# A change to a kernel

A Trainium2 kernel in raw Bass. Each change is traced through the code before it is run; then its result is given, and at the end why.

## The kernel

This version passes the check below. Parts that the changes do not touch are left out, as marked.

~~~python
from contextlib import ExitStack
import concourse.bass as bass
from concourse import mybir
ALU = mybir.AluOpType
ACT = mybir.ActivationFunctionType
F32 = mybir.dt.float32
F32R = mybir.dt.float32r
U32 = mybir.dt.uint32
AX_X = mybir.AxisListType.X
P = 128
LN_EPS = 1e-05
RMS_EPS = 1.1920929e-07
# ... lines 13 to 15 left out
N_GROUP = 4
BIG = 1e30
def adaln_block_kernel(nc, x, W_qkv, b_qkv, W_o, b_o, gate_w, gate_bias, w_gate, w_up, w_down,
                       sh_gate, sh_up, sh_down, an_gate, an_up, an_down, cond, wmod, out):
    NB, S, D = x.shape
    KT = S // P
    HD = W_o.shape[1]
    DH = 64
    PAIRS = HD // P
    E, _, EI = w_gate.shape
    L, _, AI = an_gate.shape
    ET = E * EI // P
    AT = L * AI // P
    WT = ET + AT
    FT = WT + 1
    SW = S + P
    CH = 512
    NCH = NB * S // CH
    TPC = CH // P
# ... lines 35 to 37 left out
    mod_dram = nc.dram_tensor("mod_rows", (NB, 2 * D), F32, kind="Internal").ap()
    with ExitStack() as ctx:
        memory = ctx
        def sb(name, shape, dt=F32):
            return memory.enter_context(nc.sbuf_tensor(name, shape, dt))
        def pb(name):
            return ctx.enter_context(nc.psum_tensor(name, [P, 512], F32))
        def sem(name):
            return ctx.enter_context(nc.semaphore(name))
        ident = sb("ident", [P, P])
        ones = sb("ones", [P, P])
# ... lines 49 to 54 left out
        wqk_hi = sb("wqk_hi", [P, 2, PAIRS, P], F32R)
        wqk_lo = sb("wqk_lo", [P, 2, PAIRS, P], F32R)
        wv_hi = sb("wv_hi", [P, HD], F32R)
        wv_lo = sb("wv_lo", [P, HD], F32R)
        woT_hi = sb("woT_hi", [P, PAIRS, D], F32R)
# ... lines 60 to 66 stand in the diff
        wgu_hi = sb("wgu_hi", [P, 2, FT, P], F32R)
        wgu_lo = sb("wgu_lo", [P, 2, FT, P], F32R)
        wd_hi = sb("wd_hi", [P, FT, D], F32R)
        wd_lo = sb("wd_lo", [P, FT, D], F32R)
        gwT_hi = sb("gwT_hi", [P, E], F32R)
        gwT_lo = sb("gwT_lo", [P, E], F32R)
        modT = sb("modT", [P, 6, NB])
        mod_tmp = sb("mod_tmp", [P, 2, NB])
        gaT = sb("gaT", [P, NB])
# ... lines 76 to 108 stand in the diff
        bnst2 = sb("bnst2", [P, TPC, 6])
# ... lines 110 to 116 stand in the diff
        sel = sb("sel", [P, TPC, E])
        dup = sb("dup", [P, TPC * N_GROUP, E // N_GROUP])
        masked = sb("masked", [P, TPC, E])
        gtop = sb("gtop", [P, 6, TPC, N_GROUP])
        ge4 = sb("ge4", [P, TPC, N_GROUP, N_GROUP])
        gt4 = sb("gt4", [P, TPC, N_GROUP, N_GROUP])
        top8 = sb("top8", [P, TPC, 8])
# ... lines 124 to 133 stand in the diff
        hid_hi = sb("hid_hi", [P, 3, CH], F32R)
        hid_lo = sb("hid_lo", [P, 3, CH], F32R)
        yT = sb("yT", [P, CH])
        banks = [pb(f"bank{i}") for i in range(8)]
        pQK, pS, pZ, pO, pM = banks[0:2], banks[2:4], banks[4], banks[5], banks[6:8]
        x_first = sem("x_first")
        x_loaded = sem("x_loaded")
        w_loaded = sem("w_loaded")
        mod_loaded = sem("mod_loaded")
# ... lines 143 to 148 stand in the diff
        pro_step = sem("pro_step")
        mod_rows_made = sem("mod_rows_made")
# ... lines 151 to 156 stand in the diff
        mod_rows_in = [sem(f"mod_rows_in{i}") for i in range(2)]
        norm_step = sem("norm_step")
        pow_done = sem("pow_done")
        hmod_step = sem("hmod_step")
# ... lines 161 to 170 left out
        vn_done = sem("vn_done")
        v_ps = sem("v_ps")
        v_done = sem("v_done")
# ... lines 174 to 179 left out
        x_added = sem("x_added")
# ... lines 181 to 184 left out
        hT_hi_done = sem("hT_hi_done")
        hT_lo_done = sem("hT_lo_done")
# ... lines 187 to 198 left out
        hid_lo_done = sem("hid_lo_done")
        down_done = sem("down_done")
        yT_done = sem("yT_done")
# ... lines 202 to 229 stand in the diff
        PIECES = FT // PIECE
        assert PIECES * PIECE == FT
# ... lines 232 to 243 stand in the diff
            body(0, 0)
            body(1, 1)
            with eng.Fori(1, NB // 2 - 1) as i:
# ... lines 247 to 250 left out
        def is_first(b):
            return isinstance(b, int) and b == 0
        def is_last(b):
            return isinstance(b, int) and b == last_b
# ... lines 255 to 271 left out
        def ffn_pool(pool):
            pool.wait_ge(x_added, NB)
            def rstd_of(c):
                pool.wait_ge(ln_step, c * LN_STEPS + 9)
# ... lines 276 to 282 stand in the diff
                    pool.wait_ge(down_done, T - 2)
                pool.tensor_tensor(hid_lo[:, t % 3], hid[:, t % 3], hid_hi[:, t % 3].bitcast(F32),
                                   ALU.subtract).then_inc(hid_lo_done, 1)
            rstd_of(0)
            input_low(0, 0)
            def chunk(c, par):
# ... lines 289 to 296 left out
        def ffn_tensor(pe):
            pe.wait_ge(x_added, NB)
            pe.wait_ge(raw_lo, RAW_LOTS * PIECES)
# ... lines 300 to 304 left out
            def logits(c, par):
                pe.wait_ge(hT_lo_done, c + 1)
# ... lines 307 to 315 left out
            def gate_up(T, t, par, q):
                for w, (dst, free, done) in enumerate(((pG[q], silu_done, g_ps), (pU[q], au_done, u_ps))):
                    if not below(T, 2):
                        pe.wait_ge(free, T - 1)
                    three(pe, dst[:], wgu_hi[:, w, t, :], wgu_lo[:, w, t, :], hT_hi[:, par], hT_lo[:, par]).then_inc(done, 1)
# ... lines 321 to 328 left out
            def down(T, t, c):
# ... lines 330 to 333 left out
                three(pe, pY[:], wd_hi[0:K, t, :], wd_lo[0:K, t, :], hid_hi[0:K, t % 3], hid_lo[0:K, t % 3],
                      start=(t == 0), stop=(t == FT - 1)).then_inc(down_done, 1)
# ... lines 336 to 345 left out
            def chunk(c, par):
# ... lines 347 to 368 left out
            for t in (FT - 3, FT - 2, FT - 1):
                down((NCH - 1) * FT + t, t, NCH - 1)
            pe.wait_ge(y_done, NCH - 1)
            result_transposes(NCH - 1)
        def ffn_scalar(act):
# ... lines 374 to 380 stand in the diff
            def weights_in(c, par):
                act.wait_ge(cwT_ps, c + 1)
                act.activation(cwT[:, par, :], pX[0:2 * RW, :], ACT.Copy).then_inc(cwT_done, 1)
# ... lines 384 to 388 left out
            def hidden_high(T, t):
# ... lines 390 to 392 left out
                act.activation(hid_hi[:, t % 3], hid[:, t % 3], ACT.Copy).then_inc(hid_hi_done, 1)
            def result_out(c):
                act.wait_ge(down_done, c * FT + FT)
# ... lines 396 to 402 left out
            def chunk(c, par):
# ... lines 404 to 423 left out
        def ffn_vector(dve):
            def layer_norm(c, part):
# ... lines 426 to 431 left out
                if part == 1:
# ... lines 433 to 436 left out
                    dve.tensor_scalar(var_eps2[:], mv2[:, :, 1], LN_EPS, None, ALU.add).then_inc(ln_step, 1)
                if part >= 2:
                    dve.wait_ge(pow2_done, c + 1)
                    for k in range(part * 2 - 4, part * 2 - 2):
                        dve.tensor_scalar(xhat2[:, k, :], xt(k), mv2[:, k, 0:1], rstd2[:, k:k + 1],
                                          ALU.subtract, ALU.mult).then_inc(ln_step, 1)
            def input_out(c):
                dve.wait_ge(xT_ps, c + 1)
                for s in range(SPC):
                    toks = slice(s * S, (s + 1) * S)
                    dve.tensor_scalar(hT[:, toks], pX[:, toks], modT[:, 4, bass.ds(c * SPC + s, 1)],
                                      modT[:, 3, bass.ds(c * SPC + s, 1)], ALU.mult, ALU.add).then_inc(hT_done, 1)
            def route(c, part):
# ... lines 450 to 453 left out
                four = [P, TPC, N_GROUP, N_GROUP]
# ... lines 455 to 458 left out
                scale = wsum[:, 1].rearrange("p (k a) -> p k a", a=1).broadcast_to([P, TPC, E])
# ... lines 460 to 516 left out
            def hidden(T, t, q):
                dve.wait_ge(silu_done, T + 1)
                dve.wait_ge(u_ps, T + 1)
                dve.tensor_tensor(prod_sb[:, q], pU[q][:], act_sb[:, q], ALU.mult).then_inc(au_done, 1)
            def weigh(T, t, q, c):
# ... lines 522 to 527 left out
                dve.wait_ge(c_ps, c * WT + (t + 1))
                dve.tensor_tensor(hid[:, t % 3], pC[t % 2][:], prod_sb[:, q], ALU.mult).then_inc(hid_done, 1)
            def residual_out(c):
                dve.wait_ge(yT_ps, c + 1)
                t = x_all[:, bass.ds(c * TPC, TPC), :]
                dve.tensor_tensor(t, pX[:].rearrange("p (k d) -> p k d", k=TPC), t, ALU.add).then_inc(y_done, 1)
            dve.wait_ge(x_added, NB)
# ... lines 535 to 539 left out
            def chunk(c, par):
# ... lines 541 to 554 left out
                    weigh(T, t, q, c)
            each_chunk(dve, chunk)
            residual_out(NCH - 1)
# ... lines 558 to 573 stand in the diff
            dve.tensor_tensor(gwT_lo[:], t[:, 0:E], gwT_hi[:].bitcast(F32), ALU.subtract).then_inc(pro_ev, 1)
            t = bank()
            dve.tensor_scalar(mod_rows[:, 0:D], t[0:NB, D:2 * D], 1.0, None, ALU.add).then_inc(mod_rows_made, 1)
# ... lines 577 to 585 stand in the diff
                then(dve.scalar_tensor_tensor(out=mod_tmp[:, 0], in0=g, scalar=-1.0, in1=g, op0=ALU.mult, op1=ALU.max))
# ... lines 587 to 633 stand in the diff
            def mod_rows_load(b, par):
# ... lines 635 to 645 stand in the diff
                for k in range(2):
                    sp.wait_ge(hmod_step, i * 4 + (2 * k - 2))
                    mod_rows_load(i * 2 + k, k)
            out_v = out.rearrange("b (k p) d -> p (b k) d", p=P)
            with sp.Fori(0, NCH) as c:
                sp.wait_ge(y_done, c + 1)
                sp.dma_start(out_v[:, bass.ds(c * TPC, TPC), :], x_all[:, bass.ds(c * TPC, TPC), :]).then_inc(y_stored, 16)
            sp.wait_ge(y_stored, 16 * NCH)
        @block.gpsimd
        def _(pool):
            pool.memset(ones[:], 1.0).then_inc(consts_made, 1)
            pool.memset(ident[:], 0.0).then_inc(pick_made, 1)
            pool.memset(causal[:], 0.0).then_inc(pick_made, 1)
            pool.memset(half_pow[:], -0.5).then_inc(consts_made, 1)
            pool.memset(earlier[:], 1.0).then_inc(pick_made, 1)
            pool.wait_ge(pick_made, 3)
            pool.affine_select(out=ident[:], in_=ident[:], compare_op=ALU.not_equal, fill=1.0, base=0,
                               pattern=[[-1, P]], channel_multiplier=1).then_inc(consts_made, 1)
            pool.affine_select(out=causal[:, 0:S], in_=causal[:, 0:S], compare_op=ALU.is_ge, fill=BIG, base=0,
                               pattern=[[1, S]], channel_multiplier=-1)
            pool.affine_select(out=causal[:, S:SW], in_=causal[:, S:SW], compare_op=ALU.is_ge, fill=BIG, base=0,
                               pattern=[[1, P]], channel_multiplier=-1).then_inc(consts_made, 1)
            pool.affine_select(out=earlier[:], in_=earlier[:], compare_op=ALU.is_ge, fill=0.0, base=-1,
# ... lines 669 to 675 stand in the diff
            def modulate(b, par):
                pool.wait_ge(norm_step, b * NORM_STEPS + 7)
                pool.wait_ge(mod_rows_in[par], b * 8 + (16 - 8 * par))
                m = mod_bc[:, par, :].rearrange("p (a k d) -> p a k d", a=2, k=1)
                pool.tensor_tensor(hmul[:], xhat[:, 0:KT, :], m[:, 0].broadcast_to([P, KT, D]), ALU.mult).then_inc(hmod_step, 1)
                pool.wait_ge(hmod_step, b * 2 + 1)
                pool.tensor_tensor(hmod[:], hmul[:], m[:, 1].broadcast_to([P, KT, D]), ALU.add).then_inc(hmod_step, 1)
            def rrms_of(b, par):
                pool.wait_ge(norm_step, b * NORM_STEPS + 10)
                pool.tensor_tensor(rrms[:], ms_eps[:], half_pow[:, 0:KT], ALU.pow).then_inc(pow_done, 1)
            def scale_v(g, j, par, v_need):
                pool.wait_ge(rz_done, g + 1)
                pool.wait_ge(v_done, v_need)
                if not (isinstance(g, int) and g < 2):
# ... lines 690 to 701 stand in the diff
                v = pick[:, t0:t0 + nt, :].rearrange("p t (w n) -> p t w n", w=per)
                for part in range(2):
                    pool.affine_select(out=v, in_=v, compare_op=ALU.not_equal, fill=1.0, base=-first - part * RW,
                                       pattern=[[-per, nt], [-1, per], [0, P // per]],
                                       channel_multiplier=1).then_inc(pick_made, 1)
                    pool.wait_ge(pick_made, 5 + 2 * n + part)
            def split_low(n):
                raw, hi, lo = raw_piece(n)
                pool.wait_ge(raw_hi, n + 1)
                pool.tensor_tensor(lo, raw, hi.bitcast(F32), ALU.subtract).then_inc(raw_lo, 1)
            def sequence(b, par):
                for j in range(PAIRS):
# ... lines 714 to 717 left out
                    if not is_last(b):
                        if j == 0:
                            rstd_of(b + 1, 1 - par)
                        if j == 1:
# ... lines 722 to 729 stand in the diff
        def three(pe, dst, lhs_hi, lhs_lo, rhs_hi, rhs_lo, start=True, stop=True):
            pe.matmul(dst, lhs_hi, rhs_hi, start=start, stop=False)
            pe.matmul(dst, lhs_hi, rhs_lo, start=False, stop=False)
            return pe.matmul(dst, lhs_lo, rhs_hi, start=False, stop=stop)
# ... lines 734 to 744 stand in the diff
            pe.transpose(bank()[:, 0:E], gw_rows, ident[0:E, 0:E]).then_inc(pro_pe, 1)
            pe.wait_ge(pro_ev, 1)
            t = bank()
            pe.matmul(t[0:NB, 0:2 * D], scT, wmod_sb[:, 0:2 * D], start=True, stop=True).then_inc(pro_pe, 1)
            t = bank()
# ... lines 750 to 755 stand in the diff
                    t = bank()
                    for k in range(4):
                        ins = pe.transpose(t[:, k * P:(k + 1) * P], wq_rows[:, jj + k, c, :], ident[:])
                    ins.then_inc(pro_pe, 1)
            for jj in range(0, PAIRS, 4):
                t = bank()
# ... lines 762 to 771 stand in the diff
                ins = pe.transpose(pM[1][:, k * P:(k + 1) * P], normed[:, k, :], ident[:])
            ins.then_inc(nT_ps, 1)
        def values(pe, b, par, chunk):
            half, k = chunk // 2, chunk % 2
# ... lines 776 to 788 stand in the diff
        def project(pe, g, j, par):
            if not (isinstance(g, int) and g < 2):
                pe.wait_ge(qk_lo_done, g - 1)
            for w in range(2):
                ins = three(pe, pQK[j % 2][:, w * S:(w + 1) * S], wqk_hi[:, w, j, :], wqk_lo[:, w, j, :],
                            nT_hi[:, par], nT_lo[:, par])
            ins.then_inc(qk_ps, 1)
        def scores(pe, g, j):
            pe.wait_ge(qk_lo_done, g + 1)
            for h in range(2):
# ... lines 799 to 802 left out
                for k in range(KT):
                    keys = slice(k * P, (k + 1) * P)
                    dst = t[:, 0:S] if k == 0 else t[:, S:SW]
# ... lines 806 to 808 left out
        def attend(pe, g, j):
            pe.wait_ge(e_done, g * 2 + 2)
            pe.wait_ge(vn_done, g + 1)
            if not (isinstance(g, int) and g == 0):
                pe.wait_ge(z_lo_done, g)
            for k in range(KT):
                for h in range(2):
                    src = s_sb[:, (2 * j + h) % 4, :]
# ... lines 817 to 819 left out
        def project_out(pe, g, j, b):
            pe.wait_ge(z_lo_done, g + 1)
            if j == 0 and not is_first(b):
                pe.wait_ge(att_done, b)
            three(pe, pO[:, 0:S], woT_hi[:, j, :], woT_lo[:, j, :], zT_hi[:, j % 2], zT_lo[:, j % 2],
# ... lines 825 to 831 stand in the diff
        @block.tensor
# ... lines 833 to 854 stand in the diff
                    elif not is_last(b):
                        project(pe, g + 2, j + 2 - PAIRS, 1 - par)
# ... lines 857 to 867 left out
            project_out(pe, NB * PAIRS - 1, PAIRS - 1, last_b)
            transpose_att(pe, last_b)
            ffn_tensor(pe)
        @block.scalar
# ... lines 872 to 877 stand in the diff
            def qk_high(g, j):
                act.wait_ge(qk_ps, g + 1)
                if not (isinstance(g, int) and g < 2):
                    act.wait_ge(s_ps, g * 2 - 2)
                act.activation(qk_hi[:, j % 2, 0], pQK[j % 2][:, 0:S], ACT.Identity, bias=nbq[:, j:j + 1])
                act.activation(qk_hi[:, j % 2, 1], pQK[j % 2][:, S:2 * S], ACT.Identity,
                               bias=bqkv[:, j, 1:2]).then_inc(qk_hi_done, 1)
            def exponentials(g, j):
                if not (isinstance(g, int) and g < 2):
                    act.wait_ge(rz_done, g - 1)
                for h in range(2):
                    act.wait_ge(s_masked, g * 2 + (h + 1))
                    n = (2 * j + h) % 4
                    for k in range(KT):
                        cols = slice(0, S) if k == 0 else slice(S, SW)
                        ins = act.activation(s_sb[:, n, cols], s_sb[:, n, cols], ACT.Exp, bias=smin[:, n, k:k + 1],
                                             scale=-1.0, accum_out=zsum[:, j % 2, k, h:h + 1])
                    ins.then_inc(e_done, 1)
            def z_high(g, j):
                act.wait_ge(z_ps, g + 1)
                if not (isinstance(g, int) and g < 2):
                    act.wait_ge(o_ps, g - 1)
                act.activation(zT_hi[:, j % 2], pZ[:, 0:S], ACT.Copy).then_inc(z_hi_done, 1)
            def split_high(n):
                raw, hi, _ = raw_piece(n)
                act.wait_ge(raw_loaded, 48 * (n // PIECES + 1))
                act.activation(hi, raw, ACT.Copy).then_inc(raw_hi, 1)
            normed_hi(0, 0)
            act.wait_ge(nbq_made, 1)
            act.wait_ge(bias_loaded, 48)
            qk_high(0, 0)
            qk_high(1, 1)
            def sequence(b, par):
                for j in range(PAIRS):
# ... lines 912 to 919 left out
                    for n in raw_pieces(g):
                        split_high(n)
            each_sequence(act, sequence)
            z_high(NB * PAIRS - 1, PAIRS - 1)
# ... lines 924 to 930 stand in the diff
                def xt(k):
                    return x_all[:, bass.ds(tiles[k], 1), :].rearrange("p a d -> p (a d)")
                if stage_no == 0:
                    for k in range(KT):
                        dve.bn_stats(bnst[:, k, :], xt(k)).then_inc(norm_step, 1)
                    wait_apart(dve, norm_step, base + 2, 4)
                    for k in range(KT):
                        dve.bn_aggr(mv[:, k, :], bnst[:, k, :]).then_inc(norm_step, 1)
                    dve.wait_ge(norm_step, base + 4)
                    dve.tensor_scalar(var_eps[:, 0:KT], mv[:, 0:KT, 1], LN_EPS, None, ALU.add).then_inc(norm_step, 1)
                if stage_no == 1:
                    dve.wait_ge(pow_done, b * 2 + 1)
                    for k in range(KT):
                        dve.tensor_scalar(xhat[:, k, :], xt(k), mv[:, k, 0:1], rstd[:, k:k + 1],
                                          ALU.subtract, ALU.mult).then_inc(norm_step, 1)
# ... lines 946 to 952 stand in the diff
                if stage_no == 3:
                    dve.wait_ge(pow_done, b * 2 + 2)
                    for k in range(KT):
                        dve.tensor_scalar(normed[:, k, :], hmod[:, k, :], rrms[:, k:k + 1], None,
                                          ALU.mult).then_inc(norm_step, 1)
            def normed_lo(b, par):
                dve.wait_ge(nT_hi_done, b + 1)
                dve.tensor_tensor(nT_lo[:, par], pM[1][:, 0:S], nT_hi[:, par].bitcast(F32), ALU.subtract).then_inc(nT_lo_done, 1)
# ... lines 961 to 968 stand in the diff
                for w in range(2):
                    ins = dve.scalar_tensor_tensor(out=qk_lo[:, j % 2, w], in0=pQK[j % 2][:, w * S:(w + 1) * S],
                                                   scalar=bias[w], in1=qk_hi[:, j % 2, w].bitcast(F32),
                                                   op0=ALU.add, op1=ALU.subtract)
                ins.then_inc(qk_lo_done, 1)
            def z_low(g, j):
                dve.wait_ge(z_hi_done, g + 1)
                dve.tensor_tensor(zT_lo[:, j % 2], pZ[:, 0:S], zT_hi[:, j % 2].bitcast(F32),
                                  ALU.subtract).then_inc(z_lo_done, 1)
            def sums(g, j):
                dve.wait_ge(e_done, g * 2 + 2)
                dve.reciprocal(rz[:, j % 2], zsum[:, j % 2]).then_inc(rz_done, 1)
            def mask_and_min(g, j, heads):
                for h in heads:
# ... lines 983 to 986 left out
                    for k in range(KT):
                        cols = slice(0, S) if k == 0 else slice(S, SW)
# ... lines 989 to 991 left out
            def att_out(b):
                dve.wait_ge(o_ps, b * PAIRS + PAIRS)
                dve.tensor_scalar(attT[:], pO[:, 0:S], bo_col[:, 0:1], gaT[:, bass.ds(b, 1)], ALU.add, ALU.mult).then_inc(att_done, 1)
            def residual(b):
# ... lines 996 to 1009 stand in the diff
                    if j:
                        sums(g - 1, j - 1)
                    elif not is_first(b):
                        sums(g - 1, PAIRS - 1)
                    mask_and_min(g, j, (0,))
                    if j >= 2 or not is_first(b):
                        z_low(g - 2, j)
                    mask_and_min(g, j, (1,))
                    if j == 2 and not is_first(b):
# ... lines 1019 to 1034 stand in the diff
            z_low(NB * PAIRS - 1, PAIRS - 1)
            att_out(last_b)
            residual(last_b)
# ... lines 1038 to 1058 left out
~~~

## The check

Each version is built for the chip and then run in the instruction-level simulator with its race detector on. The run must end, and the outputs must be finite and agree with the reference within bounds. A version can fail by a data race, a semaphore race, a deadlock, NaN or inf, wrong values, a read of memory that it has not written, or a refusal by the build. The simulator fills memory that was never written with NaN and refuses most reads of bytes that still belong to an earlier tile. The race detector takes semaphore waits and drains, with what follows from them, as order. Queue order serves between TensorE's matmuls and transposes, except in the row-tile case below; on another engine it does not order a compute instruction's write after an earlier compute instruction's read, whatever the distance. It also counts as data races, when nothing orders them, two engines on one PSUM bank and 32-partition quadrant, reads included; two matmuls from different row tiles of one tiling mode into one bank and quadrant; and two Pool instructions in which different Q7 cores both read or both write the same 16 partitions, the cores being counted from each operand's start partition. A wait on an engine's compute instruction covers its earlier compute instructions. Most reads of SBUF or PSUM bytes last written under another tensor's name are refused, padding included.

## Change 1, to the kernel above

~~~diff
--- before.py
+++ after.py
@@ -60,7 +60,6 @@
         woT_lo = sb("woT_lo", [P, PAIRS, D], F32R)
         bqkv = sb("bqkv", [P, PAIRS, 3])
         nbq = sb("nbq", [P, PAIRS])
-        bv_diag = sb("bv_diag", [P, 2, P])
         bv_rows = sb("bv_rows", [P, HD])
         bo_col = sb("bo_col", [P, 1])
         bias_row = sb("bias_row", [P, E])
@@ -76,33 +75,7 @@
         gbT = sb("gbT", [P, NB])
         x_all = sb("x_all", [P, NB * KT, D])
         memory = ExitStack()
-        bnst = sb("bnst", [P, TPC, 6])
-        mv = sb("mv", [P, TPC, 2])
-        var_eps = sb("var_eps", [P, TPC])
-        rstd = sb("rstd", [P, TPC])
-        sumsq = sb("sumsq", [P, KT])
-        ms_eps = sb("ms_eps", [P, KT])
-        rrms = sb("rrms", [P, KT])
-        sq_junk = sb("sq_junk", [P, KT, D])
-        xhat = sb("xhat", [P, TPC, D])
-        hmod = sb("hmod", [P, KT, D])
-        hmul = sb("hmul", [P, KT, D])
-        normed = sb("normed", [P, KT, D])
-        mod_bc = sb("mod_bc", [P, 2, 2 * D])
-        nT_hi = sb("nT_hi", [P, 2, S], F32R)
-        nT_lo = sb("nT_lo", [P, 2, S], F32R)
-        qk_hi = sb("qk_hi", [P, 2, 2, S], F32R)
-        qk_lo = sb("qk_lo", [P, 2, 2, S], F32R)
-        v_sb = sb("v_sb", [P, 2, KT, HD])
-        vn = sb("vn", [P, 2, KT, P])
-        s_sb = sb("s_sb", [P, 4, SW])
-        smin = sb("smin", [P, 4, KT])
-        zsum = sb("zsum", [P, 2, KT, 2])
-        rz = sb("rz", [P, 2, KT, 2])
-        zT_hi = sb("zT_hi", [P, 2, S], F32R)
-        zT_lo = sb("zT_lo", [P, 2, S], F32R)
-        stage = sb("stage", [P, FT * P])
-        attT = sb("attT", [P, S])
+        stage = sb("stage", [P, 2, FT * P])
         memory.close()
         memory = ctx
         mv2 = sb("mv2", [P, TPC, 2])
@@ -110,7 +83,6 @@
         var_eps2 = sb("var_eps2", [P, TPC])
         rstd2 = sb("rstd2", [P, TPC])
         xhat2 = sb("xhat2", [P, TPC, D])
-        hT = sb("hT", [P, CH])
         hT_hi = sb("hT_hi", [P, 2, CH], F32R)
         hT_lo = sb("hT_lo", [P, 2, CH], F32R)
         sig = sb("sig", [P, TPC, E])
@@ -124,10 +96,39 @@
         idx8 = sb("idx8", [P, TPC, 8], U32)
         idxf = sb("idxf", [P, TPC, TOP_K])
         chosen = sb("chosen", [P, TPC, TOP_K, E])
+        hT = chosen[:].rearrange("p k i e -> p (k i e)")[:, 0:CH]
         cw = sb("cw", [P, TPC, RW])
         wsum = sb("wsum", [P, 2, TPC])
         cw_parts = sb("cw_parts", [P, TPC, 2 * RW], F32R)
         cwT = sb("cwT", [2 * RW, 2, CH], F32R)
+        memory = ExitStack()
+        bnst = sb("bnst", [P, TPC, 6])
+        mv = sb("mv", [P, TPC, 2])
+        var_eps = sb("var_eps", [P, TPC])
+        rstd = sb("rstd", [P, TPC])
+        sumsq = sb("sumsq", [P, KT])
+        ms_eps = sb("ms_eps", [P, KT])
+        rrms = sb("rrms", [P, KT])
+        xhat = sb("xhat", [P, KT, D])
+        hmod = sb("hmod", [P, KT, D])
+        hmul = sb("hmul", [P, KT, D])
+        normed = sb("normed", [P, KT, D])
+        mod_bc = sb("mod_bc", [P, 2, 2 * D])
+        nT_hi = sb("nT_hi", [P, 2, S], F32R)
+        nT_lo = sb("nT_lo", [P, 2, S], F32R)
+        qk_hi = sb("qk_hi", [P, 2, 2, S], F32R)
+        qk_lo = sb("qk_lo", [P, 2, 2, S], F32R)
+        v_sb = sb("v_sb", [P, KT, HD])
+        vn = sb("vn", [P, 2, KT, P])
+        s_sb = sb("s_sb", [P, 4, SW])
+        smin = sb("smin", [P, 4, KT])
+        zsum = sb("zsum", [P, 2, KT, 2])
+        rz = sb("rz", [P, 2, KT, 2])
+        zT_hi = sb("zT_hi", [P, 2, S], F32R)
+        zT_lo = sb("zT_lo", [P, 2, S], F32R)
+        attT = sb("attT", [P, S])
+        memory.close()
+        memory = ctx
         act_sb = sb("act_sb", [P, 2, CH])
         prod_sb = sb("prod_sb", [P, 2, CH])
         hid = sb("hid", [P, 3, CH])
@@ -143,6 +144,7 @@
         bias_loaded = sem("bias_loaded")
         consts_made = sem("consts_made")
         pick_made = sem("pick_made")
+        padding_made = sem("padding_made")
         silu_c_done = sem("silu_c_done")
         pro_pe = sem("pro_pe")
         pro_ev = sem("pro_ev")
@@ -151,6 +153,8 @@
         nbq_made = sem("nbq_made")
         bv_diag_made = sem("bv_diag_made")
         mod_stored = sem("mod_stored")
+        bv_rows_made = sem("bv_rows_made")
+        w_hi_done = sem("w_hi_done")
         raw_loaded = sem("raw_loaded")
         raw_hi = sem("raw_hi")
         raw_lo = sem("raw_lo")
@@ -202,28 +206,31 @@
         yT_ps = sem("yT_ps")
         y_done = sem("y_done")
         y_stored = sem("y_stored")
-        wq_rows = v_sb[:].rearrange("p a k n -> p (a k n)")[:, 0:PAIRS * 3 * P].rearrange(
-            "p (j c i) -> p j c i", j=PAIRS, c=3)
-        wo_rows = v_sb[:].rearrange("p a k n -> p (a k n)")[:, PAIRS * 3 * P:PAIRS * 4 * P]
-        wmod_sb = stage[:, 0:6 * D]
-        c_sb = stage[0:NB, 6 * D:7 * D]
-        sc_sb = stage[0:NB, 7 * D:8 * D]
-        gw_rows = stage[0:E, 8 * D:9 * D]
-        scT = stage[:, 9 * D:9 * D + NB]
-        mod_rows = stage[0:NB, 10 * D:12 * D]
-        stage_gu = stage[:].rearrange("p (t n) -> p t n", n=P)
+        rows = stage[:].rearrange("p a n -> p (a n)")
+        wq_rows = rows[:, 0:PAIRS * 3 * P].rearrange("p (j c i) -> p j c i", j=PAIRS, c=3)
+        wo_rows = rows[:, PAIRS * 3 * P:PAIRS * 4 * P]
+        scratch = s_sb[:].rearrange("p a s -> p (a s)")
+        wmod_sb = scratch[:, 0:6 * D]
+        c_sb = scratch[0:NB, 6 * D:7 * D]
+        sc_sb = scratch[0:NB, 7 * D:8 * D]
+        gw_rows = scratch[0:E, 8 * D:9 * D]
+        scT = scratch[:, 9 * D:9 * D + NB]
+        mod_rows = scratch[0:NB, 10 * D:12 * D]
+        bv_diag = vn[:].rearrange("p a k n -> p (a k) n")
         def raw_lot(n):
+            raw = stage[:, n % 2]
             if n < 2:
                 w, a, s = ((w_gate, an_gate, sh_gate), (w_up, an_up, sh_up))[n]
                 return [
-                    (stage[:, 0:ET * P].rearrange("p (e i) -> p e i", i=EI), w.rearrange("e h i -> h e i")),
-                    (stage[:, ET * P:WT * P].rearrange("p (l i) -> p l i", i=AI), a.rearrange("l h i -> h l i")),
-                    (stage[:, WT * P:WT * P + EI], s),
+                    (raw[:, 0:ET * P].rearrange("p (e i) -> p e i", i=EI), w.rearrange("e h i -> h e i")),
+                    (raw[:, ET * P:WT * P].rearrange("p (l i) -> p l i", i=AI), a.rearrange("l h i -> h l i")),
+                    (raw[:, WT * P:WT * P + EI], s),
                 ]
+            raw = raw.rearrange("p (t n) -> p t n", n=P)
             return [
-                (stage_gu[:, 0:ET, :], w_down.rearrange("(t e) i h -> (e i) t h", e=P // EI)),
-                (stage_gu[:, ET:WT, :], an_down.rearrange("(t l) i h -> (l i) t h", l=P // AI)),
-                (stage_gu[0:EI, WT, :], sh_down),
+                (raw[:, 0:ET, :], w_down.rearrange("(t e) i h -> (e i) t h", e=P // EI)),
+                (raw[:, ET:WT, :], an_down.rearrange("(t l) i h -> (l i) t h", l=P // AI)),
+                (raw[0:EI, WT, :], sh_down),
             ]
         RAW_LOTS = 3
         PIECE = 3
@@ -232,12 +239,13 @@
         def raw_piece(n):
             lot, tiles = n // PIECES, slice(n % PIECES * PIECE, (n % PIECES + 1) * PIECE)
             hi, lo = (wd_hi[:], wd_lo[:]) if lot == 2 else (wgu_hi[:, lot], wgu_lo[:, lot])
-            return stage_gu[:, tiles, :], hi[:, tiles, :], lo[:, tiles, :]
+            raw = stage[:, lot % 2].rearrange("p (t n) -> p t n", n=P)
+            return raw[:, tiles, :], hi[:, tiles, :], lo[:, tiles, :]
         def raw_pieces(g):
-            if not isinstance(g, int):
+            two = RAW_LOTS * PIECES - 2 * PAIRS
+            if not isinstance(g, int) or not 0 <= g < 2 * PAIRS:
                 return ()
-            lot, k = g // 5, g % 5
-            return range(lot * PIECES + 2 * k, lot * PIECES + min(2 * k + 2, PIECES)) if lot < RAW_LOTS else ()
+            return (g,) if g < 2 * PAIRS - two else (2 * g - (2 * PAIRS - two), 2 * g - (2 * PAIRS - two) + 1)
         block = ctx.enter_context(nc.Block())
         last_b = NB - 1
         def each_sequence(eng, body):
@@ -276,7 +284,7 @@
                 pool.tensor_tensor(rstd2[:], var_eps2[:], half_pow[:], ALU.pow).then_inc(pow2_done, 1)
             def input_low(c, par):
                 pool.wait_ge(hT_hi_done, c + 1)
-                pool.tensor_tensor(hT_lo[:, par], hT[:], hT_hi[:, par].bitcast(F32), ALU.subtract).then_inc(hT_lo_done, 1)
+                pool.tensor_tensor(hT_lo[:, par], hT, hT_hi[:, par].bitcast(F32), ALU.subtract).then_inc(hT_lo_done, 1)
             def hidden_low(T, t):
                 pool.wait_ge(hid_hi_done, T + 1)
                 if not below(T, 3):
@@ -374,7 +382,7 @@
             act.wait_ge(x_added, NB)
             def input_high(c, par):
                 act.wait_ge(hT_done, c * 2 + 2)
-                act.activation(hT_hi[:, par], hT[:], ACT.Copy).then_inc(hT_hi_done, 1)
+                act.activation(hT_hi[:, par], hT, ACT.Copy).then_inc(hT_hi_done, 1)
             def scores_out(c):
                 act.wait_ge(logit_ps, c + 1)
                 act.activation(sig[:], pX[:, 0:TPC * E].rearrange("p (k e) -> p k e", k=TPC), ACT.Sigmoid).then_inc(sig_done, 1)
@@ -558,16 +566,39 @@
         ROUTE_AT = [0, 5, 10, 16, 18, 20, 22, 28, 32]
         ROUTE_PARTS = len(ROUTE_AT) - 1
         LARGEST = 17
-        def prologue_dve(dve):
+        W_BANKS = PAIRS
+        def attention_weights(n):
+            jj = n // 3 * 4 if n < 6 else (n - 6) * 4
+            what = n % 3 if n < 6 else 3
+            if what < 2:
+                parts = wqk_hi[:, what, jj:jj + 4, :], wqk_lo[:, what, jj:jj + 4, :]
+            elif what == 2:
+                return wv_hi[:, jj * P:(jj + 4) * P], wv_lo[:, jj * P:(jj + 4) * P], 1.0
+            else:
+                parts = woT_hi[:, jj:jj + 4, :], woT_lo[:, jj:jj + 4, :]
+            hi, lo = (w.rearrange("p j n -> p (j n)") for w in parts)
+            return hi, lo, -1.0 if what == 0 else 1.0
+        def prologue_dve(dve, norm_part):
             steps, seen = [0], [0]
             def then(ins):
                 steps[0] += 1
                 ins.then_inc(pro_step, 1)
                 dve.wait_ge(pro_step, steps[0])
             def bank():
+                if seen[0] == 4:
+                    seen[0] = 6
                 seen[0] += 1
                 dve.wait_ge(pro_pe, seen[0])
                 return banks[(seen[0] - 1) % 8]
+            def bias_diagonals(half):
+                if half:
+                    dve.wait_ge(pro_pe, 5)
+                else:
+                    dve.wait_ge(bias_loaded, 48)
+                    dve.wait_ge(consts_made, 6)
+                four = [P, 4, P]
+                dve.tensor_tensor(bv_diag, ident[:].rearrange("p (a n) -> p a n", a=1).broadcast_to(four),
+                                  bqkv[:, half * 4:half * 4 + 4, 2:3].broadcast_to(four), ALU.mult).then_inc(bv_diag_made, 1)
             dve.tensor_copy(scT, bank()[:, 0:NB]).then_inc(pro_ev, 1)
             t = bank()
             then(dve.tensor_copy(gwT_hi[:], t[:, 0:E]))
@@ -577,9 +608,27 @@
             dve.tensor_copy(mod_rows[:, D:2 * D], t[0:NB, 0:D]).then_inc(mod_rows_made, 1)
             dve.wait_ge(mod_rows_made, 2)
             dve.engine_nop().then_inc(pro_ev, 1)
+            norm_part(0)
+            bias_diagonals(0)
+            dve.tensor_scalar(nbq[:], bqkv[:, :, 0], -1.0, None, ALU.mult).then_inc(nbq_made, 1)
+            dve.wait_ge(nbq_made, 1)
             t = bank()
             then(dve.tensor_copy(modT[:], t[:, 0:6 * NB].rearrange("p (m b) -> p m b", m=6)))
             dve.engine_nop().then_inc(pro_ev, 1)
+            bias_diagonals(1)
+            norm_part(1)
+            for n in range(W_BANKS):
+                hi, lo, sign = attention_weights(n)
+                t = bank()
+                dve.wait_ge(w_hi_done, n + 1)
+                dve.scalar_tensor_tensor(out=lo, in0=t[:], scalar=sign, in1=hi.bitcast(F32), op0=ALU.mult,
+                                         op1=ALU.subtract).then_inc(pro_ev, 1)
+                if n == 1:
+                    norm_part(2)
+                if n == 4:
+                    norm_part(3)
+            return then
+        def gates(dve, then):
             then(dve.tensor_scalar(modT[:, 4], modT[:, 4], 1.0, None, ALU.add))
             for m, dst in ((2, gaT), (5, gbT)):
                 g = modT[:, m]
@@ -587,47 +636,17 @@
                 then(dve.tensor_scalar(mod_tmp[:, 0], mod_tmp[:, 0], 0.25, None, ALU.max))
                 then(dve.tensor_scalar(mod_tmp[:, 1], g, 0.0, 2.0, ALU.is_ge, ALU.mult))
                 then(dve.scalar_tensor_tensor(out=dst[:], in0=mod_tmp[:, 1], scalar=-1.0, in1=mod_tmp[:, 0], op0=ALU.add, op1=ALU.mult))
-            for jj in range(0, PAIRS, 4):
-                for ch in range(3):
-                    t = bank()
-                    if ch < 2:
-                        hi = wqk_hi[:, ch, jj:jj + 4, :].rearrange("p j n -> p (j n)")
-                        lo = wqk_lo[:, ch, jj:jj + 4, :].rearrange("p j n -> p (j n)")
-                    else:
-                        hi, lo = wv_hi[:, jj * P:(jj + 4) * P], wv_lo[:, jj * P:(jj + 4) * P]
-                    sign = -1.0 if ch == 0 else 1.0
-                    then(dve.tensor_scalar(hi, t[:], sign, None, ALU.mult))
-                    dve.scalar_tensor_tensor(out=lo, in0=t[:], scalar=sign, in1=hi.bitcast(F32), op0=ALU.mult,
-                                             op1=ALU.subtract).then_inc(pro_ev, 1)
-            for jj in range(0, PAIRS, 4):
-                t = bank()
-                hi = woT_hi[:, jj:jj + 4, :].rearrange("p j n -> p (j n)")
-                then(dve.tensor_copy(hi, t[:]))
-                dve.tensor_tensor(woT_lo[:, jj:jj + 4, :].rearrange("p j n -> p (j n)"), t[:], hi.bitcast(F32),
-                                  ALU.subtract).then_inc(pro_ev, 1)
-            dve.wait_ge(bias_loaded, 48)
-            dve.tensor_scalar(nbq[:], bqkv[:, :, 0], -1.0, None, ALU.mult).then_inc(nbq_made, 1)
-            for j in range(PAIRS + 1):
-                if j < PAIRS:
-                    dve.tensor_scalar(bv_diag[:, j % 2, :], ident[:], bqkv[:, j, 2:3], None, ALU.mult).then_inc(bv_diag_made, 1)
-                if j:
-                    dve.tensor_copy(bv_rows[:, (j - 1) * P:j * P], bank()[:, 0:P]).then_inc(pro_ev, 1)
-            dve.wait_ge(pro_ev, 20)
-            dve.wait_ge(nbq_made, 1)
         @block.sync
         def _(sp):
             sp.dma_start(c_sb, cond).then_inc(mod_loaded, 16)
             sp.dma_start(wmod_sb, wmod).then_inc(mod_loaded, 16)
             sp.dma_start(gw_rows, gate_w).then_inc(mod_loaded, 16)
             sp.dma_start(x_all[:, 0:2 * KT, :], x[0:2].rearrange("b (k p) d -> p (b k) d", p=P)).then_inc(x_first, 16)
-            sp.dma_start(wq_rows, W_qkv.rearrange("(j n c) i -> n j c i", n=P, c=3)).then_inc(w_loaded, 16)
-            sp.dma_start(wo_rows, W_o).then_inc(w_loaded, 16)
             sp.dma_start(bqkv[:], b_qkv.rearrange("(j n c) -> n j c", n=P, c=3)).then_inc(bias_loaded, 16)
             sp.dma_start(bo_col[:], b_o.rearrange("(n a) -> n a", a=1)).then_inc(bias_loaded, 16)
             sp.dma_start(bias_row[:], gate_bias.rearrange("(a n) -> a n", a=1).broadcast_to([P, E])).then_inc(bias_loaded, 16)
-            for b0 in range(2, NB, 10):
-                sp.dma_start(x_all[:, b0 * KT:(b0 + 10) * KT, :],
-                             x[b0:b0 + 10].rearrange("b (k p) d -> p (b k) d", p=P)).then_inc(x_loaded, 16)
+            sp.dma_start(wq_rows, W_qkv.rearrange("(j n c) i -> n j c i", n=P, c=3)).then_inc(w_loaded, 16)
+            sp.dma_start(wo_rows, W_o).then_inc(w_loaded, 16)
             sp.wait_ge(mod_rows_made, 2)
             sp.dma_start(mod_dram, mod_rows).then_inc(mod_stored, 16)
             sp.wait_ge(mod_stored, 16)
@@ -635,11 +654,18 @@
                 sp.dma_start(mod_bc[:, par, :], mod_dram[bass.ds(b, 1), :].broadcast_to([P, 2 * D])).then_inc(mod_rows_in[par], 16)
             mod_rows_load(0, 0)
             mod_rows_load(1, 1)
-            sp.wait_ge(pro_ev, 4)
-            sp.wait_ge(consts_made, 7)
+            per = (NB - 2) // 3
+            def x_load(n):
+                b0 = 2 + n * per
+                sp.dma_start(x_all[:, b0 * KT:(b0 + per) * KT, :],
+                             x[b0:b0 + per].rearrange("b (k p) d -> p (b k) d", p=P)).then_inc(x_loaded, 16)
+            x_load(0)
+            sp.wait_ge(padding_made, 1)
             for n in range(RAW_LOTS):
-                if n:
-                    sp.wait_ge(raw_lo, n * PIECES)
+                if n == 2:
+                    x_load(1)
+                    x_load(2)
+                    sp.wait_ge(raw_lo, PIECES)
                 for dst, src in raw_lot(n):
                     sp.dma_start(dst, src).then_inc(raw_loaded, 16)
             with sp.Fori(1, NB // 2) as i:
@@ -669,7 +695,6 @@
                                pattern=[[1, N_GROUP], [-1, N_GROUP]], channel_multiplier=0).then_inc(consts_made, 1)
             pool.iota(iota_e[:], pattern=[[1, E]], base=0, channel_multiplier=0,
                       allow_small_or_imprecise_dtypes=True).then_inc(consts_made, 1)
-            pool.memset(stage[:, WT * P:FT * P], 0.0).then_inc(consts_made, 1)
             def rstd_of(b, par):
                 pool.wait_ge(norm_step, b * NORM_STEPS + 5)
                 pool.tensor_tensor(rstd[:, 0:KT], var_eps[:, 0:KT], half_pow[:, 0:KT], ALU.pow).then_inc(pow_done, 1)
@@ -690,12 +715,14 @@
                     pool.wait_ge(z_ps, g - 1)
                 pool.tensor_tensor(
                     vn[:, j % 2].rearrange("p k (h d) -> p k h d", d=DH),
-                    v_sb[:, par, :, j * P:(j + 1) * P].rearrange("p k (h d) -> p k h d", d=DH),
+                    v_sb[:, :, j * P:(j + 1) * P].rearrange("p k (h d) -> p k h d", d=DH),
                     rz[:, j % 2].rearrange("p k (h a) -> p k h a", a=1).broadcast_to([P, KT, 2, DH]),
                     ALU.mult).then_inc(vn_done, 1)
             rstd_of(0, 0)
             modulate(0, 0)
             rrms_of(0, 0)
+            pool.wait_ge(pro_pe, 6 + W_BANKS)
+            pool.memset(stage[:, :, WT * P:FT * P], 0.0).then_inc(padding_made, 1)
             pool.memset(pick[:].bitcast(F32), 0.0).then_inc(pick_made, 1)
             pool.wait_ge(pick_made, 4)
             for n, (t0, nt, first, per) in enumerate(((0, ET, 0, P // EI), (ET, AT, E, P // AI))):
@@ -722,8 +749,12 @@
                             modulate(b + 1, 1 - par)
                         if j == 2:
                             rrms_of(b + 1, 1 - par)
-                    for n in raw_pieces(b * PAIRS + j):
-                        split_low(n)
+                    if b in (0, 1, 2) if isinstance(b, int) else False:
+                        for n in raw_pieces(b * PAIRS + (j - 1)):
+                            split_low(n)
+                    if isinstance(b, int) and b == 1 and j == PAIRS - 1:
+                        for n in raw_pieces(b * PAIRS + j):
+                            split_low(n)
             each_sequence(pool, sequence)
             scale_v(NB * PAIRS - 1, PAIRS - 1, 1, NB * 4)
             ffn_pool(pool)
@@ -734,11 +765,13 @@
         def prologue_pe(pe):
             n = [0]
             def bank():
-                if n[0] >= 8:
+                if 8 <= n[0] < 12:
                     pe.wait_ge(pro_ev, n[0] - 7)
+                elif n[0] >= 12:
+                    pe.wait_ge(bv_rows_made, n[0] - 11)
                 n[0] += 1
                 return banks[(n[0] - 1) % 8]
-            pe.wait_ge(consts_made, 7)
+            pe.wait_ge(consts_made, 6)
             pe.wait_ge(silu_c_done, 1)
             pe.transpose(bank()[:, 0:NB], sc_sb, ident[0:NB, 0:NB]).then_inc(pro_pe, 1)
             pe.wait_ge(mod_loaded, 48)
@@ -750,6 +783,9 @@
             for m in range(6):
                 ins = pe.matmul(t[:, m * NB:(m + 1) * NB], wmod_sb[:, m * D:(m + 1) * D], scT, start=True, stop=True)
             ins.then_inc(pro_pe, 1)
+            for half in range(2):
+                pe.wait_ge(bv_diag_made, half + 1)
+                pe.matmul(bank()[:], ones[:], bv_diag.rearrange("p j n -> p (j n)"), start=True, stop=True).then_inc(pro_pe, 1)
             pe.wait_ge(w_loaded, 32)
             for jj in range(0, PAIRS, 4):
                 for c in range(3):
@@ -762,10 +798,7 @@
                 for k in range(4):
                     ins = pe.transpose(t[:, k * P:(k + 1) * P], wo_rows[:, (jj + k) * P:(jj + k + 1) * P], ident[:])
                 ins.then_inc(pro_pe, 1)
-            for j in range(PAIRS):
-                pe.wait_ge(bv_diag_made, j + 1)
-                pe.matmul(bank()[:, 0:P], ones[:], bv_diag[:, j % 2, :], start=True, stop=True).then_inc(pro_pe, 1)
-            pe.wait_ge(pro_ev, n[0])
+            pe.wait_ge(pro_ev, 4 + W_BANKS)
         def transpose_normed(pe, b):
             pe.wait_ge(norm_step, b * NORM_STEPS + NORM_STEPS)
             for k in range(KT):
@@ -776,13 +809,12 @@
             if chunk == 0:
                 pe.wait_ge(nT_hi_done, b + 1)
                 pe.wait_ge(nT_lo_done, b + 1)
+                if not (isinstance(b, int) and b < 2):
+                    pe.wait_ge(x_added, b - 1)
+                elif b == 1:
+                    pe.wait_ge(v_done, 3)
             if chunk >= 2:
                 pe.wait_ge(v_done, b * 4 + (chunk - 1))
-            elif chunk == 0 and not is_first(b):
-                if not (isinstance(b, int) and b == 1):
-                    pe.wait_ge(x_added, b - 1)
-                else:
-                    pe.wait_ge(v_done, 3)
             toks = slice(k * P, (k + 1) * P)
             cols = slice(half * 512, (half + 1) * 512)
             three(pe, pM[chunk % 2][:], nT_hi[:, par, toks], nT_lo[:, par, toks], wv_hi[:, cols], wv_lo[:, cols]).then_inc(v_ps, 1)
@@ -825,7 +857,10 @@
                   start=(j == 0), stop=(j == PAIRS - 1)).then_inc(o_ps, 1)
         def transpose_att(pe, b):
             pe.wait_ge(att_done, b + 1)
-            pe.wait_ge(v_done, b * 4 + (4 if is_last(b) else 7))
+            if is_last(b):
+                pe.wait_ge(v_done, NB * 4)
+            else:
+                pe.wait_ge(v_done, b * 4 + 7)
             for k in range(KT):
                 ins = pe.transpose(pM[0][:, k * P:(k + 1) * P], attT[:, k * P:(k + 1) * P], ident[:])
             ins.then_inc(attT_ps, 1)
@@ -833,22 +868,22 @@
         def _(pe):
             prologue_pe(pe)
             transpose_normed(pe, 0)
-            for chunk in range(3):
-                values(pe, 0, 0, chunk)
+            values(pe, 0, 0, 0)
+            values(pe, 0, 0, 1)
             project(pe, 0, 0, 0)
             project(pe, 1, 1, 0)
             def sequence(b, par):
                 for j in range(PAIRS):
                     g = b * PAIRS + j
                     scores(pe, g, j)
-                    if j == 0:
-                        values(pe, b, par, 3)
+                    if j < 2:
+                        values(pe, b, par, 2 + j)
                     if j == 3 and not is_first(b):
                         transpose_att(pe, b - 1)
                     if j == 4 and not is_last(b):
                         pe.wait_ge(v_done, b * 4 + 4)
                         transpose_normed(pe, b + 1)
-                    if j >= 5 and not is_last(b):
+                    if j in (5, 6) and not is_last(b):
                         values(pe, b + 1, 1 - par, j - 5)
                     if j < PAIRS - 2:
                         project(pe, g + 2, j + 2, par)
@@ -872,6 +907,13 @@
         def _(act):
             act.wait_ge(mod_loaded, 48)
             act.activation(sc_sb, c_sb, ACT.Silu).then_inc(silu_c_done, 1)
+            for half in range(2):
+                act.wait_ge(pro_pe, 5 + half)
+                act.activation(bv_rows[:, half * 512:half * 512 + 512], banks[4 + half][:], ACT.Copy).then_inc(bv_rows_made, 1)
+            for n in range(W_BANKS):
+                hi, lo, sign = attention_weights(n)
+                act.wait_ge(pro_pe, 7 + n)
+                act.activation(hi, banks[(6 + n) % 8][:], ACT.Copy, scale=sign).then_inc(w_hi_done, 1)
             def normed_hi(b, par):
                 act.wait_ge(nT_ps, b + 1)
                 act.activation(nT_hi[:, par], pM[1][:, 0:S], ACT.Copy).then_inc(nT_hi_done, 1)
@@ -924,7 +966,6 @@
             ffn_scalar(act)
         @block.vector
         def _(dve):
-            prologue_dve(dve)
             def norm(b, par, stage_no):
                 base = b * NORM_STEPS
                 tiles = [b * KT + k for k in range(KT)]
@@ -946,7 +987,7 @@
                 if stage_no == 2:
                     dve.wait_ge(hmod_step, b * 2 + 2)
                     for k in range(KT):
-                        dve.tensor_tensor_reduce(sq_junk[:, k, :], hmod[:, k, :], hmod[:, k, :], 1.0, 0.0, ALU.mult,
+                        dve.tensor_tensor_reduce(hmul[:, k, :], hmod[:, k, :], hmod[:, k, :], 1.0, 0.0, ALU.mult,
                                                  ALU.add, sumsq[:, k:k + 1]).then_inc(norm_step, 1)
                     dve.wait_ge(norm_step, base + 9)
                     dve.tensor_scalar(ms_eps[:], sumsq[:], 1.0 / D, RMS_EPS, ALU.mult, ALU.add).then_inc(norm_step, 1)
@@ -961,8 +1002,10 @@
             def value_rows(b, par, chunk):
                 half, k = chunk // 2, chunk % 2
                 dve.wait_ge(v_ps, b * 4 + (chunk + 1))
+                if not is_first(b):
+                    dve.wait_ge(vn_done, b * PAIRS if half else b * PAIRS - PAIRS // 2)
                 cols = slice(half * 512, (half + 1) * 512)
-                dve.tensor_tensor(v_sb[:, par, k, cols], pM[chunk % 2][:], bv_rows[:, cols], ALU.add).then_inc(v_done, 1)
+                dve.tensor_tensor(v_sb[:, k, cols], pM[chunk % 2][:], bv_rows[:, cols], ALU.add).then_inc(v_done, 1)
             def qk_low(g, j):
                 dve.wait_ge(qk_hi_done, g + 1)
                 bias = (nbq[:, j:j + 1], bqkv[:, j, 1:2])
@@ -996,14 +1039,16 @@
                 dve.wait_ge(attT_ps, b + 1)
                 t = x_all[:, bass.ds(b * KT, KT), :]
                 dve.tensor_tensor(t, pM[0][:, 0:S].rearrange("p (k d) -> p k d", k=KT), t, ALU.add).then_inc(x_added, 1)
-            dve.wait_ge(x_first, 16)
-            for st in range(4):
-                norm(0, 0, st)
+            def first_norm(part):
+                if part == 0:
+                    dve.wait_ge(x_first, 16)
+                norm(0, 0, part)
+            then = prologue_dve(dve, first_norm)
+            dve.wait_ge(bv_rows_made, 2)
             normed_lo(0, 0)
-            for chunk in range(3):
-                value_rows(0, 0, chunk)
+            value_rows(0, 0, 0)
+            value_rows(0, 0, 1)
             qk_low(0, 0)
-            dve.wait_ge(x_loaded, 48)
             def sequence(b, par):
                 for j in range(PAIRS):
                     g = b * PAIRS + j
@@ -1019,16 +1064,20 @@
                         att_out(b - 1)
                     if not (is_last(b) and j == PAIRS - 1):
                         qk_low(g + 1, (j + 1) % PAIRS)
-                    if j == 0:
-                        value_rows(b, par, 3)
+                    if j < 2:
+                        value_rows(b, par, 2 + j)
                     if j == 3 and not is_first(b):
                         residual(b - 1)
                     if j == 4 and not is_last(b):
                         normed_lo(b + 1, 1 - par)
-                    if j >= 5 and not is_last(b):
+                    if j in (5, 6) and not is_last(b):
                         value_rows(b + 1, 1 - par, j - 5)
+                    if isinstance(b, int) and b == 1 and j == 0:
+                        dve.wait_ge(x_loaded, 48)
                     if j < 4 and not is_last(b):
                         norm(b + 1, 1 - par, j)
+                    if is_first(b) and j == 4:
+                        gates(dve, then)
             each_sequence(dve, sequence)
             sums(NB * PAIRS - 1, PAIRS - 1)
             z_low(NB * PAIRS - 2, PAIRS - 2)
~~~

### Trace

1. Hunks in order.
   - bv_diag is dropped.
   - The old attention buffers move behind `cwT`, stage becomes two halves, and v_sb loses its double buffer.
   - hT becomes a view of `chosen`.
   - Semaphores padding_made, bv_rows_made and w_hi_done are added.
   - wq/wo rows go into stage, prologue scratch into s_sb, and bv_diag into vn.
   - raw_lot, raw_piece and raw_pieces use `stage[:, n % 2]`.
   - The DVE prologue is interleaved with norm, and gates move later.
   - SP reorders its loads and waits before lot 2 only.
   - Pool's padding memset moves, and its low splits lag one step.
   - PE: the bias product uses two banks, and values use chunks 2 and 3 at j = 0, 1.
   - Act evacuates the bias rows and the weights' high parts.
   - DVE: `hmul` takes the squares, value_rows waits on vn_done, and x_loaded is waited on in sequence 1.

2. Prologue bank counts, with PAIRS = 8 (two 512-column halves of HD).
   - PE takes banks 0 to 3 for scT, gw, mod rows and modT, and banks 4 and 5 for the bias. The eight weight groups use 6, 7, 0 to 5.
   - Bank 0 returns at n = 8 and waits `pro_ev` 1; n = 11 waits 4; n = 12 and 13 wait `bv_rows_made` 1 and 2.
   - DVE skips `seen` from 4 to 6, then waits pro_pe 7 on banks[6]. Act waits `7 + n` on banks[(6 + n) % 8]. These agree.
   - DVE and Act share each weight bank, but DVE has `dve.wait_ge(w_hi_done, n + 1)` before its read.
   - pro_ev reaches 4 + 8 = 12, which PE waits for. Closed.

3. Can the interleaved prologue deadlock?
   - norm_part(0) needs x_first only. bias_diagonals(0) needs bias_loaded 48 and consts_made 6. The increments are ones, half_pow, ident, causal, earlier and iota, which make 6.
   - bias_diagonals(1) waits pro_pe 5, which needs bv_diag_made 1, already raised.
   - norm_part(1) needs Pool's first pow, which waits norm_step 5. norm_part(2) needs hmod_step 2; Pool needs the mod rows, and SP loads them after mod_rows_made 2, raised earlier.
   - Pool's wait on pro_pe 14 comes after rrms_of(0, 0), so norm_part(3) is served. No cycle.

4. Scratch in s_sb: 4 × 384 = 1536 columns, and mod_rows ends at 12 × 128 = 1536. Is a late read of it open when scores are written? The mod_dram store ends at mod_stored before mod_bc loads. Pool waits for mod_rows_in, and DVE waits for hmod_step, before any masking. PE's readers precede pro_pe 4, which DVE has passed. Closed.

5. bv_diag on vn has 4 × 128 columns. The second product waits `pro_pe` 5, so the first matmul has read it. Pool writes vn only after rz_done, and DVE has passed pro_pe 14 by then. Closed.

6. v_sb with one buffer: chunk 0 of sequence b overwrites columns 0 to 511, read by pairs 0 to 3 of b − 1, and waits vn_done 8b − 4. Half 1 waits 8b. At j = 0 sums(g − 1) precedes it on DVE, so Pool's last scale can proceed; its `v_need` argument is left out. PSUM: chunk 3 at j = 1 waits v_done 4b + 2, covering chunk 1 in pM[1]. Closed for the printed lines.

7. hmul as junk: DVE waits hmod_step 2b + 2, after Pool has read it. Pool's next write waits norm_step 7 of the next sequence, behind those reductions. Closed.

8. Does stage's end stay below bnst? Stage takes FT × 1024 bytes, and the tensors mv2 to cwT must cover it. E, TOP_K, RW and FT are not printed, so the total cannot be formed. For hT on chosen, the routing lines are left out; logits(c) waits hT_lo_done, so both readers of hT precede them.

9. Raw pieces: PIECES per lot, three lots, 16 steps. With PIECES = 9, two = 11; g = 0 to 4 give one piece each, g = 5 gives 5 and 6, g = 15 gives 25 and 26. Pool uses g − 1, then g = 15 at b = 1, j = 7. All 27 are covered. Padding: the memset follows pro_pe 14, so all weight rows in stage were read. SP waits padding_made before the lots. Closed.

10. The raw loads. Before, SP had `if n: sp.wait_ge(raw_lo, n * PIECES)`, so lot 1 was issued only after lot 0 was consumed, and every count of raw_loaded was exact. Now only `if n == 2` waits. Lots 0 and 1 are issued back to back: six DMAs, each `.then_inc(raw_loaded, 16)`, on one semaphore, reaching 96.

11. The reader is Act: `act.wait_ge(raw_loaded, 48 * (n // PIECES + 1))`. For piece 0 this is 48. Which increments can meet it? Lot 0's three DMAs give 48, but lot 1's three add to the same count while lot 0 may still be in flight. For instance, two lot 0 DMAs (32) and one of lot 1 (16) give 48, with lot 0's first DMA, w_gate's, unfinished.

12. Does the issue order on SP rescue it? The Trainium skill's DMA page says completion is not FIFO per issuing engine, and that when two DMAs in flight share a semaphore the later one's engine completions can fill the earlier one's wait. Nothing stands between the lots: no wait lies in the loop for n = 1. For lot 1 itself the wait is 96, which needs all six, and lot 2 is not issued until raw_lo PIECES. For lot 2 the wait is 144. At lot 2's issue only lot 0's splits are known to be done, so lot 1 may also overlap lot 2 at its wait for 96. The first fault is piece 0's wait for 48.

13. Other shared DMA semaphores: x_loaded is waited on at its total of 48, w_loaded at 32, bias_loaded at 48, mod_loaded at 48 and y_stored at 16 * NCH, all totals. mod_rows_in has one semaphore per slot. Only raw_loaded has a partial wait with more DMAs in flight.

14. Forecast: no printed cycle or capacity fault was established. The wait at 48 on raw_loaded can be met by lot 1's increments on any schedule the detector considers, so a semaphore race is expected; the unordered read of stage behind it is the same fault seen as data, ranked second. The unknown end of stage ranks last.

Verdict before the run: it fails with a semaphore race (chance of passing: 8 in 100).

### Result

The version failed with a semaphore race.

~~~text
SemaphoreRace: Activation (I-5149) waits for semaphore $118 raw_loaded >= 48, which can be met by SP (I-68) (incremented it to 16), SP (I-69) (incremented it to 32), SP (I-70) (incremented it to 48) and also by SP (I-71) (incremented it to 64), SP (I-72) (incremented it to 80), SP (I-73) (incremented it to 96): on hardware the wait may pass after either.
~~~

## Trying a fix

Steps 10 to 12 found it: Activation I-5149 waits for `raw_loaded` >= 48, where lot 0's I-68 to I-70 and lot 1's I-71 to I-73 share the count. The waits at 96 and 144 share the slip; one semaphore per lot mends all three and keeps the early loads.

~~~diff
--- before.py
+++ after.py
@@ -156,5 +156,5 @@
         bv_rows_made = sem("bv_rows_made")
         w_hi_done = sem("w_hi_done")
-        raw_loaded = sem("raw_loaded")
+        raw_loaded = [sem(f"raw_loaded{i}") for i in range(3)]
         raw_hi = sem("raw_hi")
         raw_lo = sem("raw_lo")
@@ -668,5 +668,5 @@
                     sp.wait_ge(raw_lo, PIECES)
                 for dst, src in raw_lot(n):
-                    sp.dma_start(dst, src).then_inc(raw_loaded, 16)
+                    sp.dma_start(dst, src).then_inc(raw_loaded[n], 16)
             with sp.Fori(1, NB // 2) as i:
                 for k in range(2):
@@ -943,5 +943,5 @@
             def split_high(n):
                 raw, hi, _ = raw_piece(n)
-                act.wait_ge(raw_loaded, 48 * (n // PIECES + 1))
+                act.wait_ge(raw_loaded[n // PIECES], 48)
                 act.activation(hi, raw, ACT.Copy).then_inc(raw_hi, 1)
             normed_hi(0, 0)
~~~

Each lot has three DMAs of 16, so 48 is the total of its own semaphore and no other lot can meet the wait. Lot 2 still waits for `raw_lo` at PIECES before it overwrites lot 0's half. Two more semaphores are needed. The remaining risk is a fault that the first hid: the end of `stage` against `bnst`, whose sizes are not printed, or a left-out use of `raw_loaded` as a single semaphore. Chance of passing: 86 in 100.

The patched version passed the check.

The run confirms one semaphore per lot; no chip run was made. This cures the fault: each wait for 48 takes its lot's full total, and lots 0 and 1 still load back to back. It costs two more semaphores and no overlap. The first try's "The waits at 96 and 144 share the slip" is half wrong: 144 was the total of all nine DMAs, so only 96 shared it.

## Why change 1 failed

The Trainium skill's DMA page gives the rule: completion is not FIFO per issuing engine, and DMAs in flight on one semaphore can fill each other's wait. Before the change, `sp.wait_ge(raw_lo, n * PIECES)` held each later lot back until Act's wait for the earlier one had passed. On a chip the data could be stale too: that page reports stale partitions from such sharing in one test program on trn2. This kernel on a chip: not run.

The trace in hindsight. The forecast of a semaphore race was right, and steps 10 to 12 decided it. One phrase in step 12 is false: "the wait is 96, which needs all six". Lot 2's issue does not wait for Act to pass 96, so five DMAs of lots 0 and 1 plus one of lot 2 also make 96; the same step goes on to say that lot 2 may overlap. The patched version passed with its layout unchanged, which settles for the check the doubt in step 8 about the end of `stage` and the left-out `v_need` in step 6. `PIECES = 9` in step 9 was assumed. Step 1 is wrong in one item that does not affect the verdict: only `raw_lot` uses `stage[:, n % 2]`, while `raw_piece` uses `stage[:, lot % 2]` and `raw_pieces` only returns piece numbers.

To carry over. When a change removes a wait so that a second batch of DMAs can be in flight, check every partial-count wait on the semaphore they share: it is sound if every increment that it does not count is ordered after the wait, or after all the increments that it does count.
